# A change to a kernel

A Trainium2 kernel in raw Bass. Each change is traced through the code before it is run; then its result is given, and at the end why.

## The inputs

The reference program's inputs, by name, type and shape:

~~~text
L0_attn_u: float32 [8, 512, 128]
L0_attn_W_in: float32 [1064, 128]
L0_attn_conv_w: float32 [288, 1, 4]
L0_attn_conv_b: float32 [288]
L0_attn_dt_bias: float32 [8]
L0_attn_A_log: float32 [8]
L0_attn_D_param: float32 [8]
L0_attn_ln_gamma: float32 [256]
L0_attn_ln_beta: float32 [256]
L0_attn_W_gate: float32 [256, 256]
L0_attn_b_gate: float32 [256]
L0_attn_W_out: float32 [128, 512]
L0_ffn_shared_up: float32 [2, 64, 128]
L0_ffn_shared_down: float32 [2, 128, 64]
L0_ffn_routed_up: float32 [16, 64, 128]
L0_ffn_routed_down: float32 [16, 128, 64]
L0_ffn_router_w: float32 [16, 128]
L1_attn_Wq: float32 [128, 128]
L1_attn_bq: float32 [128]
L1_attn_Wk: float32 [128, 128]
L1_attn_bk: float32 [128]
L1_attn_Wv: float32 [128, 128]
L1_attn_bv: float32 [128]
L1_attn_Wo: float32 [128, 128]
L1_attn_bo: float32 [128]
L1_attn_g1: float32 [128]
L1_attn_b1: float32 [128]
L1_attn_W1: float32 [128, 512]
L1_attn_c1: float32 [512]
L1_attn_W2: float32 [512, 128]
L1_attn_c2: float32 [128]
L1_attn_g2: float32 [128]
L1_attn_b2: float32 [128]
L1_ffn_gate_w: float32 [8, 128]
L1_ffn_gate_b: float32 [8]
L1_ffn_w1: float32 [8, 512, 128]
L1_ffn_b1: float32 [8, 512]
L1_ffn_w2: float32 [8, 128, 512]
L1_ffn_b2: float32 [8, 128]
~~~

## The kernel

This version passes the check below. Parts that the changes do not touch are left out, as marked.

~~~python
from contextlib import ExitStack
import numpy as np
import concourse.bass as bass
from concourse import mybir
F32 = mybir.dt.float32
BF16 = mybir.dt.bfloat16
ALU = mybir.AluOpType
ACT = mybir.ActivationFunctionType
AXX = mybir.AxisListType.X
P = 128
BATCH, SEQ = 8, 512
TILES = SEQ // P
NT = BATCH * TILES
EPS = 1e-5
HEADS, HDIM, NSTATE, INNER, TAPS = 8, 32, 16, 256, 4
# ... lines 16 to 19 left out
GROUPS = 4
KEYS = 3 * WIN
FFN = 512
EXP1, EDIM1 = 8, 512
# ... lines 24 to 31 left out
    at, out = 0, {}
    for name, width in layout:
# ... lines 34 to 36 left out
def wait(eng, sem, value):
    if isinstance(value, int) and value <= 0:
        return
    eng.wait_ge(sem, value)
# ... lines 41 to 44 left out
def over_sequences(eng, body):
    body(0)
    with eng.Fori(1, BATCH) as n:
        body(n)
class Core:
    def __init__(self, nc, ctx):
        self.nc, self.ctx = nc, ctx
    def sb(self, name, shape, dt=F32):
        t = self.ctx.enter_context(self.nc.sbuf_tensor(name, shape, dt))
        return t
    def sem(self, name):
        return self.ctx.enter_context(self.nc.semaphore(name))
def norm_phase(nc, core, tag, x, x_loaded, w_small, n_small, n_exp, bias_row, logits, top8, xn_tokens):
    with ExitStack() as ctx:
        sb = lambda name, shape, dt=F32: ctx.enter_context(nc.sbuf_tensor(tag + name, shape, dt))
        sem = lambda name: ctx.enter_context(nc.semaphore(tag + name))
# ... lines 61 to 123 left out
            def _(pool):
                def sequence(n):
                    pool.wait_ge(mv_done, TILES * n + TILES)
                    wait(pool, xn_done, TILES * n)
                    nc.gpsimd.tensor_tensor(var_eps[:, :], mean_var[:, :, 1], core.eps[:, 0:TILES], ALU.add).then_inc(vareps_done, 1)
                    pool.wait_ge(vareps_done, n + 1)
                    nc.gpsimd.tensor_tensor(rstd[:, :], var_eps[:, :], core.minus_half[:, 0:TILES], ALU.pow).then_inc(rstd_done, 1)
                pool.wait_ge(core.params_in, core.params_count)
                over_sequences(pool, sequence)
# ... lines 133 to 154 left out
            def _(act):
                def sequence(n):
                    for c in range(TILES):
                        t = n * TILES + c
                        act.wait_ge(turned, t + 1)
                        wait(act, small_mm, t - TILES + 1)
                        nc.scalar.activation(xnT_tile[:, c, :], ps_turn[c % 2][:, 0:P], ACT.Copy).then_inc(xnT_done, 1)
                        nc.scalar.activation(core.xnT[:, bass.ds(t * P, P)], ps_turn[c % 2][:, 0:P], ACT.Copy).then_inc(xnT_done, 1)
                        if xn_tokens is not None:
                            nc.scalar.activation(xn_tokens[:, bass.ds(t * P, P)], xn[:, c, :], ACT.Copy).then_inc(xnT_done, 1)
                over_sequences(act, sequence)
def routing0_phase(nc, core, logits, top8, dt_bias, a_log):
    with ExitStack() as ctx:
        sb = lambda name, shape, dt=F32: ctx.enter_context(nc.sbuf_tensor("r0_" + name, shape, dt))
        sem = lambda name: ctx.enter_context(nc.semaphore("r0_" + name))
# ... lines 170 to 237 left out
            def _(act):
                act.wait_ge(dve_step, 1)
                nc.scalar.activation(one_plus[:, :, :], pre[:, :, :], ACT.Abs).then_inc(abs_done, 1)
                act.wait_ge(abs_done, 1)
                nc.scalar.activation(small_exp[:, :, :], one_plus[:, :, :], ACT.Exp, scale=-1.0).then_inc(act_ready, 1)
                nc.scalar.activation(a_exp[:, :], a_log, ACT.Exp).then_inc(act_ready, 1)
                act.wait_ge(dve_step, 2)
                nc.scalar.activation(shifted[:, :, :], shifted[:, :, :], ACT.Exp).then_inc(act_ready, 1)
                act.wait_ge(dve_step, 10)
                nc.scalar.activation(log_1p[:, :, :], one_plus[:, :, :], ACT.Ln).then_inc(act_ready, 1)
                act.wait_ge(sums_copied, 2)
                nc.scalar.activation(core.exp_cum[:, :, :], core.cum[:, :, :], ACT.Exp).then_inc(act_ready, 1)
                nc.scalar.activation(flat(core.exp_total), core.bank[1][:, 0:NT * HEADS], ACT.Exp).then_inc(act_ready, 1)
                nc.scalar.activation(core.w_end[:, :, :], core.w_end[:, :, :], ACT.Exp).then_inc(act_ready, 1)
            @block.tensor
            def _(pe):
                pe.wait_ge(decay_ready, 1)
                nc.tensor.matmul(core.bank[0][:, 0:NT * HEADS], core.upper[:, :], flat(decay), start=True, stop=True).then_inc(sums_ready, 1)
                nc.tensor.matmul(core.bank[1][:, 0:NT * HEADS], core.ones[:, :], flat(decay), start=True, stop=True).then_inc(sums_ready, 1)
def experts0_phase(nc, core, w_up, w_down):
    with ExitStack() as ctx:
        sb = lambda name, shape, dt=F32: ctx.enter_context(nc.sbuf_tensor("m0_" + name, shape, dt))
        sem = lambda name: ctx.enter_context(nc.semaphore("m0_" + name))
# ... lines 261 to 263 left out
        up_done, gelu_done, gates_in, spread_done, gated_done, down_done, added = (
# ... lines 265 to 270 left out
        with nc.Block() as block:
# ... lines 272 to 308 left out
            def _(act):
                def sequence(n):
                    for m in range(UPS):
                        act.wait_ge(up_done, n * UPS + m + 1)
                        if m == 0:
                            wait(act, down_done, (n - 1) * UPS + 1)
                            out = gated[:, 0, :]
                        else:
                            wait(act, gated_done, n * ROUTED + m - 2)
                            out = hidden[:, (m - 1) % 2, :]
                        nc.scalar.activation(out, ps_up[m % 3][:, :], ACT.Gelu).then_inc(gelu_done, 1)
                over_sequences(act, sequence)
            @block.gpsimd
            def _(pool):
                def sequence(n):
                    for m in range(1, UPS):
                        wait(pool, spread_done, n * ROUTED + m - 2)
                        nc.gpsimd.tensor_copy(
                            gates[:, (m - 1) % 2, :, :].rearrange("p c (e u) -> p c e u", e=2),
                            core.gates0[:, bass.ds(n * TILES, TILES), 2 * (m - 1):2 * m].unsqueeze(3).to_broadcast(
                                [P, TILES, 2, EDIM0])).then_inc(gates_in, 1)
                over_sequences(pool, sequence)
            @block.vector
            def _(dve):
                def add(n):
                    dve.wait_ge(down_done, (n + 1) * UPS)
                    here = core.x[:, bass.ds(n * SEQ, SEQ)]
# ... lines 336 to 347 left out
def skip_phase(nc, core, w_zx, w_out):
    with ExitStack() as ctx:
        sb = lambda name, shape, dt=F32: ctx.enter_context(nc.sbuf_tensor("sk_" + name, shape, dt))
        sem = lambda name: ctx.enter_context(nc.semaphore("sk_" + name))
        silu = sb("silu", [P, 2, SEQ])
        skip = sb("skip", [P, 2, SEQ])
        in_done, silu_done, skip_done, out_done, added = (
# ... lines 355 to 357 left out
        with nc.Block() as block:
# ... lines 359 to 382 left out
            def _(act):
                def sequence(n):
                    for k in range(2):
                        act.wait_ge(in_done, 4 * n + 2 * k + 1)
                        wait(act, skip_done, 2 * (n - 1) + k + 1)
                        nc.scalar.activation(silu[:, k, :], ps_in[2 * k][:, :], ACT.Silu).then_inc(silu_done, 1)
                over_sequences(act, sequence)
            @block.vector
            def _(dve):
                def add(n):
                    dve.wait_ge(out_done, n + 1)
                    here = core.x[:, bass.ds(n * SEQ, SEQ)]
                    nc.vector.tensor_tensor(here, ps_out[:, :], here, ALU.add).then_inc(added, 1)
                def sequence(n):
                    wait(dve, out_done, n)
# ... lines 398 to 405 left out
def conv_phase(nc, core, w_xbc, conv_w, conv_b):
    with ExitStack() as ctx:
        sb = lambda name, shape, dt=F32: ctx.enter_context(nc.sbuf_tensor("cv_" + name, shape, dt))
        sem = lambda name: ctx.enter_context(nc.semaphore("cv_" + name))
# ... lines 410 to 415 left out
        pads_zero, in_done, first_tap, taps_done, silu_done, turned, kept = (
            sem("pads_zero"), sem("in_done"), sem("first_tap"), sem("taps_done"), sem("silu_done"), sem("turned"), sem("kept"))
        ps_in = core.bank[0:3]
        ps_turn = core.bank[3:5]
        with nc.Block() as block:
            @block.tensor
            def _(pe):
                def project(n):
                    for m in range(3):
                        wait(pe, first_tap, 3 * (n - 1) + m + 1)
                        nc.tensor.matmul(ps_in[m][:, :], w_xbc[:, m * P:(m + 1) * P],
                                         core.xnT[:, bass.ds(n * SEQ, SEQ)], start=True, stop=True).then_inc(in_done, 1)
# ... lines 428 to 488 left out
def ssm_phase(nc, core, w_gate, w_out, gamma, beta, b_gate, d_param):
    with ExitStack() as ctx:
        sb = lambda name, shape, dt=F32: ctx.enter_context(nc.sbuf_tensor("ss_" + name, shape, dt))
        sem = lambda name: ctx.enter_context(nc.semaphore("ss_" + name))
# ... lines 493 to 516 left out
        s = type("Sems", (), {k: sem(k) for k in names.split()})
# ... lines 518 to 521 left out
        HALF = HEADS // 2
# ... lines 523 to 525 left out
        with nc.Block() as block:
            @block.gpsimd
            def _(pool):
                def prepare(n, c):
# ... lines 530 to 538 left out
                    wait(pool, s.y_done, t - 1)
# ... lines 540 to 557 left out
                def steps(n):
                    for c in range(TILES):
                        if live(n, c, 0):
                            prepare(n, c)
                        if live(n, c, 2):
                            root(*back(n, c, 2))
# ... lines 564 to 566 left out
            def _(pe):
# ... lines 568 to 603 left out
                def gate(n):
                    pe.wait_ge(s.yT_done, 2 * TILES * (n + 1))
                    pe.wait_ge(s.added, n + 1)
# ... lines 607 to 611 left out
                def out(n):
# ... lines 613 to 618 left out
                    last.then_inc(s.out_done, 1)
                def steps(n):
                    for c in range(TILES):
                        if live(n, c, 0):
                            chunk(n, c)
                        ready = c == TILES - 1 and live(n, 0, 1)
                        if ready:
                            gate(n - 1)
                        if live(n, c, 1):
                            outputs(*back(n, c, 1))
                        if ready:
                            out(n - 1)
                        if live(n, c, 3):
                            turn(*back(n, c, 3))
                pe.sem_inc(s.out_done, 1)
# ... lines 634 to 637 left out
            def _(act):
                def exponentials(n, c):
                    t = tile(n, c)
                    for half in range(2):
                        act.wait_ge(s.diff_done, 2 * t + half + 1)
                        here = mix[:, half * HALF:(half + 1) * HALF, :]
                        nc.scalar.activation(here, here, ACT.Exp).then_inc(s.exp_done, 1)
# ... lines 645 to 652 left out
                def squash(n):
                    act.wait_ge(s.out_done, n + 1)
# ... lines 655 to 658 left out
                def steps(n):
                    for c in range(TILES):
                        if live(n, c, 0):
                            exponentials(n, c)
                        if c == TILES - 1 and live(n, 0, 1):
                            squash(n - 1)
                        if live(n, c, 3):
                            keep(*back(n, c, 3))
# ... lines 667 to 670 left out
            def _(dve):
                dve.sem_inc(s.added, 1)
                nc.vector.tensor_scalar(half_bias[:, :], b_gate, 0.5, None, ALU.mult).then_inc(s.halves_ready, 1)
                nc.vector.tensor_scalar(half_out[:, :], w_out[:, 2 * P:4 * P], 0.5, None, ALU.mult).then_inc(s.halves_ready, 1)
                def differences(n, c):
                    t = tile(n, c)
                    for half in range(2):
                        wait(dve, s.weights_done, 2 * (t - 1) + half + 1)
                        dve.wait_ge(s.spread_done, 2 * t + half + 1)
                        here = core.cum[:, bass.ds(t, 1), half * HALF:(half + 1) * HALF].rearrange("p o h -> p (o h)")
                        nc.vector.tensor_tensor(mix[:, half * HALF:(half + 1) * HALF, :],
                                                ps_spread[half][:, :].rearrange("p (h t) -> p h t", h=HALF),
                                                here.unsqueeze(2).to_broadcast([P, HALF, P]), ALU.subtract).then_inc(s.diff_done, 1)
# ... lines 684 to 686 left out
                def update_state(n, c):
# ... lines 688 to 694 left out
                    nc.vector.tensor_tensor(new.rearrange("p (h d) -> p h d", h=HEADS), old.rearrange("p (h d) -> p h d", h=HEADS),
                                            fade.unsqueeze(2).to_broadcast([NSTATE, HEADS, HDIM]), ALU.mult).then_inc(s.scaled_done, 1)
                    dve.wait_ge(s.scaled_done, 2 * n + c)
                    nc.vector.tensor_tensor(new, ps_state[0:NSTATE, 0:INNER], new, ALU.add).then_inc(s.state_done, 1)
                def finish(n, c):
                    t = tile(n, c)
                    b = c % 2
                    here = y[:, b, :]
# ... lines 703 to 705 left out
                    if c:
                        fade = core.exp_cum[:, bass.ds(t, 1), :].rearrange("p o h -> p (o h)")
                        nc.vector.tensor_tensor(here.rearrange("p (h d) -> p h d", h=HEADS),
                                                ps_y[:, INNER:2 * INNER].rearrange("p (h d) -> p h d", h=HEADS),
                                                fade.unsqueeze(2).to_broadcast([P, HEADS, HDIM]), ALU.mult).then_inc(s.inter_done, 1)
                        dve.wait_ge(s.inter_done, 6 * n + 2 * c - 1)
                        nc.vector.tensor_tensor(here, here, x_d[:, b, :], ALU.add).then_inc(s.inter_done, 1)
                        dve.wait_ge(s.inter_done, 6 * n + 2 * c)
                        nc.vector.tensor_tensor(here, ps_y[:, 0:INNER], here, ALU.add).then_inc(s.y_free, 1)
                    else:
                        nc.vector.tensor_tensor(here, ps_y[:, 0:INNER], x_d[:, b, :], ALU.add).then_inc(s.y_free, 1)
                    dve.wait_ge(s.y_free, t + 1)
                    nc.vector.bn_stats(stats[:, b, :], here).then_inc(s.y_done, 1)
                    dve.wait_ge(s.y_done, t + 1)
# ... lines 720 to 743 left out
                def add(n):
                    dve.wait_ge(s.out_done, n + 2)
                    here = core.x[:, bass.ds(n * SEQ, SEQ)]
                    nc.vector.tensor_tensor(here, ps_out[:, :], here, ALU.add).then_inc(s.added, 1)
# ... lines 748 to 767 left out
def attention_phase(nc, core, wq, wk, wv, bq, bk, bv, head_mask, same_head, one_hot, key_mask):
    with ExitStack() as ctx:
        sb = lambda name, shape, dt=F32: ctx.enter_context(nc.sbuf_tensor("at_" + name, shape, dt))
        sem = lambda name: ctx.enter_context(nc.semaphore("at_" + name))
        STEPS = TILES * GROUPS
        BT = P // WIN
        RING = 4
# ... lines 775 to 788 left out
        s = type("Sems", (), {k: sem(k) for k in names.split()})
# ... lines 790 to 810 left out
        with nc.Block() as block:
            @block.gpsimd
            def _(pool):
                half = q_spread[:, 2:4, :, :, :]
                nc.gpsimd.memset(half.rearrange("p g b h q -> p (g b h q)"), 0.0).then_inc(s.cleared, 1)
                def repeat_tokens(n, j):
                    t = TILES * n + j
                    wait(pool, s.v_mm, t - TILES + 1 if isinstance(n, int) else TILES * (n - 1) + j + 1)
                    wait(pool, s.q_done, GROUPS * (t - 1))
                    nc.gpsimd.tensor_copy(x_rep[:, j * BT:(j + 1) * BT, :, :],
                                          core.xnT[:, bass.ds(t * P, P)].rearrange("p (b q) -> p b q", q=WIN)
                                          .unsqueeze(2).to_broadcast([P, BT, GROUPS, WIN])).then_inc(s.x_ready, 1)
                def spread_queries(n, j):
                    pool.wait_ge(s.q_rows_done, TILES * n + j + 1)
                    wait(pool, s.score_mm, STEPS * n + GROUPS * (j - 3))
                    pool.wait_ge(s.x_ready, min(TILES * n + j + 2, NT) if isinstance(n, int) else TILES * n + j + 2)
                    for g in range(GROUPS):
                        rows = slice(WIN * g, WIN * g + WIN)
                        all_heads = [WIN, BT, GROUPS, WIN]
                        wait(pool, s.q_done, GROUPS * (TILES * n + j) + g)
                        nc.gpsimd.tensor_tensor(
# ... lines 832 to 846 stand in the diff
                sp.dma_start(kT[:, :, :].rearrange("p g k -> p (g k)"), key_mask).then_inc(s.keys_in, 16)
            @block.tensor
            def _(pe):
                def keys_queries(n, j):
                    t = TILES * n + j
# ... lines 852 to 862 left out
                def scores(n, u):
# ... lines 864 to 866 left out
                    if g == 0:
                        pe.wait_ge(s.q_done, GROUPS * (TILES * n + j + 1))
# ... lines 869 to 896 left out
                def steps(n):
                    for u in range(STEPS):
                        if tile := tile_due(n, u, 0):
                            keys_queries(*tile)
                        if tile := tile_due(n, u, VALUES):
                            values(*tile)
                        if step := step_due(n, u, SCORES):
                            scores(*step)
                        if step := step_due(n, u, WEIGH):
                            weigh_values(*step)
# ... lines 907 to 910 left out
            def _(act):
                def keys_queries(n, j):
                    t = TILES * n + j
                    act.wait_ge(s.kq_mm, t + 1)
                    wait(act, s.score_mm, STEPS * n + GROUPS * (j - 2))
# ... lines 916 to 919 left out
                    wait(act, s.q_done, GROUPS * (t - 1))
                    nc.scalar.activation(q_rows[:, j % 2, :], ps_kq[:, P:2 * P], ACT.Identity, bias=bq).then_inc(s.q_rows_done, 1)
                def exponential(n, u):
                    act.wait_ge(s.diff_done, n * STEPS + u + 1)
                    here = probs[:, u % RING, :]
                    nc.scalar.activation(here, here, ACT.Exp).then_inc(s.exp_done, 1)
                def pack(n, j):
                    t = TILES * n + j
                    act.wait_ge(s.pv_mm, GROUPS * (t + 1))
# ... lines 929 to 936 left out
                def final(n, j):
                    t = TILES * n + j
                    act.wait_ge(s.attended_done, t + 2)
                    nc.scalar.activation(core.xnT[:, bass.ds(t * P, P)], attended[:, j % 2, :], ACT.Identity, bias=bv).then_inc(s.final_done, 1)
                def steps(n):
                    for u in range(STEPS):
                        if tile := tile_due(n, u, 0):
                            keys_queries(*tile)
                        if step := step_due(n, u, SCORES):
                            exponential(*step)
                        if tile := tile_due(n, u, PACK):
                            pack(*tile)
                        if tile := tile_due(n, u, FINAL):
                            final(*tile)
                act.sem_inc(s.final_done, 1)
                act.wait_ge(s.keys_in, 16)
                act.wait_ge(s.cleared, 2)
# ... lines 954 to 958 left out
            def _(dve):
                dve.wait_ge(core.params1_in, core.params1_count)
                nc.vector.memset(q_spread[:, 0:2, :, :, :].rearrange("p g b h q -> p (g b h q)"), 0.0).then_inc(s.cleared, 1)
                dve.wait_ge(s.cleared, 2)
# ... lines 963 to 966 left out
                nc.vector.tensor_copy(v_ones[:, :, WIN:], heads.to_broadcast([P, BLOCKS * GROUPS, WIN])).then_inc(s.set_up, 1)
                def values(n, j):
                    t = TILES * n + j
                    dve.wait_ge(s.v_mm, t + 1)
                    wait(dve, s.pv_mm, STEPS * n + GROUPS * (j - 2))
                    nc.vector.tensor_tensor(v_ones[:, j * STEPS:(j + 1) * STEPS, 0:WIN], ps_v[:, :].rearrange("k (a d) -> k a d", d=WIN),
                                            heads.to_broadcast([P, STEPS, WIN]), ALU.mult).then_inc(s.v_done, 1)
# ... lines 974 to 1000 left out
                def steps(n):
                    for u in range(STEPS):
                        if tile := tile_due(n, u, VALUES_OUT):
                            values(*tile)
                        if step := step_due(n, u, SCORES):
                            maximum(*step)
                        if step := step_due(n, u, TURN):
                            turn(*step)
                        if step := step_due(n, u, SCORES):
                            differences(*step)
                        if tile := tile_due(n, u, DIVIDE):
                            divide(*tile)
                over_sequences(dve, steps)
                steps(BATCH)
def mlp_phase(nc, core, wo, w_f1, w_f2, c1, bo, g1, b1, c2, g2, b2):
    with ExitStack() as ctx:
        sb = lambda name, shape, dt=F32: ctx.enter_context(nc.sbuf_tensor("ml_" + name, shape, dt))
        sem = lambda name: ctx.enter_context(nc.semaphore("ml_" + name))
# ... lines 1019 to 1032 left out
        s = type("Sems", (), {k: sem(k) for k in names.split()})
        raw_done, stats_done, mv_done, vareps_done, rstd_done, norm_done = (
            [sem(f"{k}{i}") for i in range(2)] for k in ("raw_done", "stats_done", "mv_done", "vareps_done", "rstd_done", "norm_done"))
# ... lines 1036 to 1039 left out
        here = lambda t, n: t[:, bass.ds(n * SEQ, SEQ)].rearrange("p (c d) -> p c d", c=TILES)
        with nc.Block() as block:
            @block.gpsimd
            def _(pool):
                def inputs(n):
                    wait(pool, s.wo_mm, n)
                    nc.gpsimd.tensor_copy(aT[:, :], core.xnT[:, bass.ds(n * SEQ, SEQ)]).then_inc(s.a_ready, 1)
                    wait(pool, raw_done[0], n)
                    nc.gpsimd.tensor_copy(base[:, :, :], here(core.xn2, n)).then_inc(s.base_part, 1)
# ... lines 1049 to 1072 left out
                def steps(n):
                    if live(n, 0, 0):
                        inputs(n)
                        root(n, 0)
                        scale_h(n)
                    if live(n, 0, 1):
                        root(n - 1, 1)
                        finish(n - 1)
# ... lines 1081 to 1109 left out
                def steps(n):
                    if live(n, 0, 0):
                        project(n)
                    if live(n, 0, 1):
                        mlp(n - 1)
# ... lines 1115 to 1117 left out
            def _(act):
                def steps(n):
                    act.wait_ge(s.turned, n + 1)
                    nc.scalar.activation(hT[:, :], ps_turn[:, :], ACT.Copy).then_inc(s.hT_done, 1)
                    wait(act, s.f2_mm, n)
                    for m in range(HID):
                        act.wait_ge(s.f1_mm, HID * n + m + 1)
                        nc.scalar.activation(hidden[:, m, :], ps_f1[m % 2][:, :], ACT.Gelu_apprx_tanh,
                                             bias=c1[:, m:m + 1]).then_inc(s.gelu_done, 1)
                over_sequences(act, steps)
            @block.vector
            def _(dve):
# ... lines 1130 to 1150 left out
                def second(n):
# ... lines 1152 to 1158 left out
                    nc.vector.tensor_tensor(here(core.x, n), here(core.x, n), raw[1][:, :, :], ALU.add).then_inc(s.added, 1)
                    dve.wait_ge(s.added, n + 1)
                def steps(n):
                    if live(n, 0, 0):
                        first(n)
                    if live(n, 0, 1):
# ... lines 1165 to 1171 stand in the diff
        at_w1, n_w1 = columns(W1)
        at_c1, n_c1 = columns(C1)
        at_r1, n_r1 = columns(R1)
        w1 = lsb("w1", [P, n_w1])
        c1 = lsb("c1", [P, n_c1 + GROUPS + 2 * WIN])
        r1 = lsb("r1", [P, n_r1])
        core.xn2 = lsb("xn2", [P, NT * P])
        logits = lsb("logits1", [P, NT, EXP1])
        top8 = lsb("top1", [P, NT, 8])
        core.params1_in, core.params1_count = lsem("params1_in"), 48
        W = lambda name: w1[:, at_w1[name][0]:at_w1[name][1]]
        C = lambda name: c1[:, at_c1[name][0]:at_c1[name][1]]
        R = lambda name: r1[:, at_r1[name][0]:at_r1[name][1]]
        with nc.Block() as block:
            @block.sync
            def _(sp):
                sp.dma_start(w1[:, :], ins["w1"]).then_inc(core.params1_in, 16)
# ... lines 1189 to 1200 stand in the diff
    key_mask = np.zeros((GROUPS, WIN, GROUPS, BLOCKS + 2, WIN), np.float32)
    for g in range(GROUPS):
        for which, r in enumerate([r for r in range(GROUPS) if r != g]):
            for blk in range(which, BLOCKS, 3):
                key_mask[r, :, g, blk] = np.where((key >= query) & (blk > 0), 0.0, -1e30)
                key_mask[r, :, g, blk + 2] = np.where((key <= query) & (blk < BLOCKS - 1), 0.0, -1e30)
    head_mask = ((channel[:, None] // AHD) % GROUPS == np.arange(GROUPS)) / np.sqrt(AHD)
# ... lines 1208 to 1221 left out
SLOTS = NT + EXP1 - 1
HID1 = EDIM1 // P
RING = 3
def places_phase(nc, core, logits, top8):
    with ExitStack() as ctx:
        sb = lambda name, shape, dt=F32: ctx.enter_context(nc.sbuf_tensor("pl_" + name, shape, dt))
        sem = lambda name: ctx.enter_context(nc.semaphore("pl_" + name))
# ... lines 1229 to 1232 left out
        before = sb("before", [P, EXP1, NT])
        over = sb("over", [P, EXP1, NT])
        tiles_of = sb("tiles_of", [P, EXP1])
        tiles_to = sb("tiles_to", [P, EXP1])
        start = sb("start", [P, EXP1])
        passed = sb("passed", [P, SLOTS, EXP1])
        slot_e = sb("slot_e", [P, SLOTS])
        place = sb("place", [P, NT])
        dve_step, chosen_done, counted = sem("dve_step"), sem("chosen_done"), sem("counted")
        flat = lambda t: t[:, :, :].rearrange("p a b -> p (a b)")
# ... lines 1243 to 1248 stand in the diff
            @block.vector
            def _(dve):
                count = [0]
                def step(ins):
                    count[0] += 1
# ... lines 1254 to 1259 stand in the diff
                nc.vector.scalar_tensor_tensor(flat(chosen), flat(order), 1.0, flat(chosen), ALU.is_le, ALU.mult).then_inc(chosen_done, 1)
                dve.wait_ge(counted, 2)
                step(nc.vector.tensor_copy(counts[:, :, :], core.bank[1][:, 0:NT * EXP1].rearrange("p (t e) -> p e t", e=EXP1)))
                scan(flat(before), core.restart32, flat(counts))
                step(tt(over[:, :, :], before[:, :, NT - 1:NT].to_broadcast([P, EXP1, NT]),
                        core.multiples.unsqueeze(1).to_broadcast([P, EXP1, NT]), ALU.is_gt))
                step(nc.vector.tensor_reduce(tiles_of[:, :], over[:, :, :], AXX, ALU.add))
                step(tt(before[:, :, :], before[:, :, :], counts[:, :, :], ALU.subtract))
                scan(tiles_to[:, :], core.ones[:, 0:EXP1], tiles_of[:, :])
                step(tt(start[:, :], tiles_to[:, :], tiles_of[:, :], ALU.subtract))
                step(nc.vector.tensor_scalar(start[:, :], start[:, :], float(P), None, ALU.mult))
                step(tt(before[:, :, :], before[:, :, :], start[:, :].unsqueeze(2).to_broadcast([P, EXP1, NT]), ALU.add))
                step(tt(order[:, :, :], core.bank[0][:, 0:NT * EXP1].rearrange("p (t e) -> p t e", e=EXP1),
                        before[:, :, :].rearrange("p e t -> p t e"), ALU.add))
                step(tt(order[:, :, :], order[:, :, :], chosen[:, :, :], ALU.mult))
                step(nc.vector.tensor_reduce(place[:, :], order[:, :, :], AXX, ALU.add))
                step(nc.vector.tensor_copy(core.place[:, :], place[:, :]))
                step(tt(passed[:, :, :], core.slot_numbers.unsqueeze(2).to_broadcast([P, SLOTS, EXP1]),
                        tiles_to[:, :].unsqueeze(1).to_broadcast([P, SLOTS, EXP1]), ALU.is_ge))
# ... lines 1279 to 1296 stand in the diff
        sem = lambda name: ctx.enter_context(nc.semaphore("e1_" + name))
        x = sb("x", [P, RING, P])
        xT = sb("xT", [P, RING, P])
        up = sb("up", [P, RING, EDIM1])
        hT = sb("hT", [P, RING, EDIM1])
        y = sb("y", [P, RING, P])
        names = "x_turned xT_done up_mm up_done up_turned hT_done down_mm y_done"
        s = type("Sems", (), {k: sem(k) for k in names.split()})
        x_in = [sem(f"x_in{u}") for u in range(RING)]
        y_out = [sem(f"y_out{u}") for u in range(RING)]
        ps_x, ps_up, ps_h, ps_y = core.bank[0], core.bank[1:4], core.bank[4:7], core.bank[7]
        ROUNDS = SLOTS // RING
        expert_of = lambda eng, slot: eng.value_load(core.slot_expert[0:1, bass.ds(slot, 1)], min_val=0, max_val=EXP1 - 1)
        def going(r, u, lag):
            return not isinstance(r, int) or 0 <= r * RING + u - lag < SLOTS
        def rounds(eng, body):
            body(0)
            body(1)
            with eng.Fori(2, ROUNDS) as r:
                body(r)
# ... lines 1317 to 1336 stand in the diff
                    slot = r * RING + u
                    pe.wait_ge(x_in[u], 16 * (r + 1))
                    wait(pe, s.xT_done, slot)
                    nc.tensor.transpose(ps_x[:, 0:P], x[:, u, :], core.ident).then_inc(s.x_turned, 1)
                def widen(r, u):
                    slot = r * RING + u
                    e = expert_of(pe, slot)
                    pe.wait_ge(s.xT_done, slot + 1)
                    wait(pe, s.up_done, slot - RING + 1)
                    nc.tensor.matmul(ps_up[u][:, :], xT[:, u, :], w_up[:, bass.ds(e * EDIM1, EDIM1)], start=True, stop=True).then_inc(s.up_mm, 1)
                def turn_up(r, u):
                    slot = r * RING + u
                    pe.wait_ge(s.up_done, slot + 1)
                    wait(pe, s.hT_done, slot - RING + 1)
# ... lines 1351 to 1353 left out
                def narrow(r, u):
                    slot = r * RING + u
                    e = expert_of(pe, slot)
                    pe.wait_ge(s.hT_done, slot + 1)
                    if not isinstance(slot, int) or slot:
                        pe.wait_ge(s.y_done, slot + 1)
                    for k in range(HID1):
                        last = nc.tensor.matmul(ps_y[:, 0:P], hT[:, u, k * P:(k + 1) * P], w_down[:, bass.ds((e * HID1 + k) * P, P)],
                                                start=(k == 0), stop=(k == HID1 - 1))
                    last.then_inc(s.down_mm, 1)
                def steps(r):
                    for u in range(RING):
# ... lines 1366 to 1371 stand in the diff
            def _(act):
                def steps(r):
                    for u in range(RING):
                        if going(r, u, 0):
                            slot = r * RING + u
                            act.wait_ge(s.x_turned, slot + 1)
                            wait(act, s.up_mm, slot - RING + 1)
                            nc.scalar.activation(xT[:, u, :], ps_x[:, 0:P], ACT.Copy).then_inc(s.xT_done, 1)
                        if going(r, u, 2):
                            q, v = r + (u - 2) // RING, (u - 2) % RING
                            slot = q * RING + v
                            act.wait_ge(s.up_turned, slot + 1)
                            wait(act, s.down_mm, slot - RING + 1)
                            nc.scalar.activation(hT[:, v, :], ps_h[v][:, :], ACT.Relu).then_inc(s.hT_done, 1)
                rounds(act, steps)
                steps(ROUNDS)
# ... lines 1388 to 1393 stand in the diff
                    dve.wait_ge(s.up_mm, slot + 1)
                    wait(dve, s.up_turned, slot - RING + 1)
                    nc.vector.tensor_tensor(up[:, u, :], ps_up[u][:, :], b_up[:, bass.ds(e * EDIM1, EDIM1)], ALU.add).then_inc(s.up_done, 1)
                def bias_down(r, u):
                    slot = r * RING + u
                    e = expert_of(dve, slot)
                    dve.wait_ge(s.down_mm, slot + 1)
                    if not isinstance(r, int) or r:
                        wait(dve, y_out[u], 16 * r)
                    nc.vector.tensor_tensor(y[:, u, :], ps_y[:, 0:P], b_down[:, bass.ds(e * P, P)], ALU.add).then_inc(s.y_done, 1)
                def steps(r):
                    for u in range(RING):
                        if going(r, u, 1):
                            bias_up(r + (u - 1) // RING, (u - 1) % RING)
                        if going(r, u, 3):
# ... lines 1409 to 1468 stand in the diff
    multiples = np.zeros(width)
    multiples[:NT] = np.arange(NT) * P
    return {
        "more_consts": np.concatenate([np.triu(np.ones((P, P)), 1), row(np.arange(width) % EXP1 != 0, width),
                                       row(np.arange(width) % NT != 0, width), row(multiples, width), row(np.arange(SLOTS), SLOTS)],
                                      1).astype(np.float32),
        "w_up1": a["L1_ffn_w1"].transpose(2, 0, 1).reshape(P, -1),
        "w_down1": a["L1_ffn_w2"].transpose(0, 2, 1).reshape(EXP1 * HID1, P, P).transpose(1, 0, 2).reshape(P, -1),
        "b_up1": a["L1_ffn_b1"].reshape(-1),
# ... lines 1478 to 1480 left out
def build(nc, ins, out, last_phase=99):
    with ExitStack() as ctx:
        core = Core(nc, ctx)
        sb, sem = core.sb, core.sem
        core.banks = ctx.enter_context(nc.psum_tensor("banks", [P, 8, 512], F32))
        core.bank = [core.banks[:, i, :] for i in range(8)]
        core.x = sb("x", [P, NT * P])
        core.xnT = sb("xnT", [P, NT * P])
# ... lines 1489 to 1492 left out
        c0 = sb("c0", [P, n_c0])
        r0 = sb("r0", [P, n_r0])
        consts = sb("consts", [P, 4 * P])
        core.ident, core.upper, core.ones = consts[:, 0:P], consts[:, P:2 * P], consts[:, 2 * P:3 * P]
        core.minus_half, core.eps = consts[:, 3 * P:3 * P + 64], consts[:, 3 * P + 64:4 * P]
# ... lines 1498 to 1504 stand in the diff
        R = lambda name: r0[:, at_r0[name][0]:at_r0[name][1]]
        x_rows = ins["x"].rearrange("b (c p) d -> p (b c) d", p=P)
        out_rows = out.rearrange("b (c p) d -> p (b c) d", p=P)
        def load_x(sp, n):
            sp.dma_start(core.x[:, n * SEQ:(n + 1) * SEQ].rearrange("p (c d) -> p c d", d=P),
                         x_rows[:, n * TILES:(n + 1) * TILES, :]).then_inc(x_in[min(n, 1)], 16)
        with nc.Block() as block:
            @block.sync
            def _(sp):
                load_x(sp, 0)
                sp.dma_start(consts[:, :], ins["consts"]).then_inc(core.params_in, 16)
                sp.dma_start(core.restart[:, :], ins["restart"]).then_inc(core.params_in, 16)
                sp.dma_start(c0[:, :], ins["c0"]).then_inc(core.params_in, 16)
                sp.dma_start(r0[:, :], ins["r0"].partition_broadcast(P)).then_inc(core.params_in, 16)
                sp.dma_start(w0[:, :], ins["w0"]).then_inc(core.params_in, 16)
                for n in range(1, BATCH):
                    load_x(sp, n)
        with ExitStack() as layer:
            lsb = lambda name, shape, dt=F32: layer.enter_context(nc.sbuf_tensor(name, shape, dt))
# ... lines 1524 to 1529 left out
            with ExitStack() as routing:
                logits = routing.enter_context(nc.sbuf_tensor("logits0", [P, NT, EXP0 + HEADS], F32))
                top8 = routing.enter_context(nc.sbuf_tensor("top0", [P, NT, 8], F32))
                norm_phase(nc, core, "n0_", core.x, x_in, W("w_small0"), EXP0 + HEADS, EXP0, None, logits, top8, None)
                routing0_phase(nc, core, logits, top8, R("dt_bias"), R("a_log"))
            if last_phase >= 1:
                experts0_phase(nc, core, W("w_up0"), W("w_down0"))
            if last_phase >= 2:
                skip_phase(nc, core, W("w_zx"), W("w_out"))
            if last_phase >= 3:
                core.x_tokens = lsb("x_tokens", [P, NT, INNER + NSTATE])
                core.b_rows = lsb("b_rows", [NSTATE, 2, NT * P])
# ... lines 1542 to 1548 stand in the diff
                for n in range(BATCH):
                    sp.dma_start(out_rows[:, n * TILES:(n + 1) * TILES, :],
                                 core.x[:, n * SEQ:(n + 1) * SEQ].rearrange("p (c d) -> p c d", d=P)).then_inc(out_done, 16)
                sp.wait_ge(out_done, 16 * BATCH)
def kernel(**inputs):
    import concourse.bacc as bacc
    from concourse.bass_utils import run_bass_kernel_spmd
    a = {k: np.asarray(v) for k, v in inputs.items()}
    def pack(layout, parts):
        cols, width = columns(layout)
# ... lines 1559 to 1593 left out
    ins = {k[3:]: nc.dram_tensor(k, v.shape, mybir.dt.from_np(v.dtype), kind="ExternalInput").ap() for k, v in arrays.items()}
# ... lines 1595 to 1598 left out
~~~

## The check

Each version is built for the chip and then run in the instruction-level simulator with its race detector on. The run must end, and the outputs must be finite and agree with the reference within bounds. A version can fail by a data race, a semaphore race, a deadlock, NaN or inf, wrong values, a read of memory that it has not written, or a refusal by the build. The simulator fills memory that was never written with NaN and refuses most reads of bytes that still belong to an earlier tile. The race detector takes semaphore waits and drains, with what follows from them, as order. Queue order serves between TensorE's matmuls and transposes, except in the row-tile case below; on another engine it does not order a compute instruction's write after an earlier compute instruction's read, whatever the distance. It also counts as data races, when nothing orders them, two engines on one PSUM bank and 32-partition quadrant, reads included; two matmuls from different row tiles of one tiling mode into one bank and quadrant; and two Pool instructions in which different Q7 cores both read or both write the same 16 partitions, the cores being counted from each operand's start partition. A wait on an engine's compute instruction covers its earlier compute instructions. Most reads of SBUF or PSUM bytes last written under another tensor's name are refused, padding included.

## Change 1, to the kernel above

~~~diff
--- before.py
+++ after.py
@@ -832,15 +832,24 @@
                             q_spread[rows, g, j * BT:(j + 1) * BT, :, :],
                             q_rows[rows, j % 2, :].rearrange("p (b q) -> p b q", q=WIN).unsqueeze(2).to_broadcast(all_heads),
                             head_mask[rows, :].unsqueeze(1).unsqueeze(3).to_broadcast(all_heads), ALU.mult).then_inc(s.q_done, 1)
+                SENDING = 4
                 def steps(n):
                     for j in range(TILES):
+                        if isinstance(n, int) and n < SENDING:
+                            if n == 0 and j == 0:
+                                pool.wait_ge(core.cleared, 16)
+                            for i in range(NT // (SENDING * TILES)):
+                                scatter_tile(nc, core, (n * TILES + j) * NT // (SENDING * TILES) + i)
                         if live(n, j, 0):
                             repeat_tokens(n, j)
                         if live(n, j, 1):
                             if isinstance(n, int) and n == 0 and j == 1:
                                 pool.wait_ge(s.set_up, 5)
                             spread_queries(*back(n, j, 1))
-                over_sequences(pool, steps)
+                for n in range(SENDING):
+                    steps(n)
+                with pool.Fori(SENDING, BATCH) as n:
+                    steps(n)
                 spread_queries(BATCH - 1, TILES - 1)
             @block.sync
             def _(sp):
@@ -1165,7 +1174,7 @@
                         second(n - 1)
                 over_sequences(dve, steps)
                 steps(BATCH)
-def layer1(nc, core, ins, last_phase):
+def layer1(nc, core, ins, out_rows):
     with ExitStack() as layer:
         lsb = lambda name, shape, dt=F32: layer.enter_context(nc.sbuf_tensor(name, shape, dt))
         lsem = lambda name: layer.enter_context(nc.semaphore(name))
@@ -1189,12 +1198,15 @@
                 sp.dma_start(c1[:, :], ins["c1"]).then_inc(core.params1_in, 16)
                 sp.dma_start(r1[:, :], ins["r1"].partition_broadcast(P)).then_inc(core.params1_in, 16)
                 sp.wait_ge(core.params1_in, 48)
+        routing1(nc, core, ins, layer, logits, top8)
         norm_phase(nc, core, "n1_", core.x, None, W("w_small1"), EXP1, EXP1, R("gate_b"), logits, top8, core.xn2)
+        places_phase(nc, core, logits, top8)
         attention_phase(nc, core, W("wq"), W("wk"), W("wv"), C("bq"), C("bk"), C("bv"), c1[:, n_c1:n_c1 + GROUPS],
                         c1[:, n_c1 + GROUPS:n_c1 + GROUPS + WIN], c1[:, n_c1 + GROUPS + WIN:], ins["key_mask"])
+        experts1_load(nc, core, ins, layer)
         mlp_phase(nc, core, W("wo"), W("w_f1"), W("w_f2"), C("c1"), R("bo"), R("g1"), R("b1"), R("c2"), R("g2"), R("b2"))
-        if last_phase >= 6:
-            experts1(nc, core, ins, layer, logits, top8)
+        experts1_phase(nc, core, core.sorted_x, core.sorted_y, *core.expert_weights)
+        gather_phase(nc, core, out_rows)
 def layer1_arrays(a, pack, slices):
     channel = np.arange(P)
     query, key = np.arange(WIN)[:, None], np.arange(WIN)[None, :]
@@ -1243,6 +1255,7 @@
         with nc.Block() as block:
             @block.tensor
             def _(pe):
+                pe.wait_ge(core.more_in, 16)
                 pe.wait_ge(chosen_done, 1)
                 nc.tensor.matmul(core.bank[0][:, 0:NT * EXP1], core.strict, flat(chosen), start=True, stop=True).then_inc(counted, 1)
                 nc.tensor.matmul(core.bank[1][:, 0:NT * EXP1], core.ones, flat(chosen), start=True, stop=True).then_inc(counted, 1)
@@ -1254,6 +1267,7 @@
                     ins.then_inc(dve_step, 1)
                     dve.wait_ge(dve_step, count[0])
                 tt = nc.vector.tensor_tensor
+                dve.wait_ge(core.more_in, 16)
                 scan = lambda out, keep, data: step(nc.vector.tensor_tensor_scan(out, keep, data, 0.0, ALU.mult, ALU.add))
                 step(tt(chosen[:, :, :], logits[:, :, :], top8[:, :, 0:1].to_broadcast(E), ALU.is_equal))
                 scan(flat(order), core.restart8, flat(chosen))
@@ -1279,18 +1293,6 @@
                 step(nc.vector.tensor_reduce(slot_e[:, :], passed[:, :, :], AXX, ALU.add))
                 step(nc.vector.tensor_scalar(slot_e[:, :], slot_e[:, :], float(EXP1 - 1), None, ALU.min))
                 step(nc.vector.tensor_copy(core.slot_expert[:, :], slot_e[:, :]))
-def scatter_phase(nc, core, sorted_x):
-    with ExitStack() as ctx:
-        scattered = ctx.enter_context(nc.semaphore("scattered"))
-        with nc.Block() as block:
-            @block.gpsimd
-            def _(pool):
-                pool.wait_ge(core.cleared, 16)
-                for t in range(NT):
-                    nc.gpsimd.indirect_dma_start(
-                        out=sorted_x, out_offset=bass.IndirectOffsetOnAxis(ap=core.place[:, t:t + 1], axis=0),
-                        in_=core.xn2[:, t * P:(t + 1) * P], in_offset=None).then_inc(scattered, 16)
-                pool.wait_ge(scattered, 16 * NT)
 def experts1_phase(nc, core, sorted_x, sorted_y, w_up, w_down, b_up, b_down):
     with ExitStack() as ctx:
         sb = lambda name, shape, dt=F32: ctx.enter_context(nc.sbuf_tensor("e1_" + name, shape, dt))
@@ -1317,20 +1319,24 @@
         with nc.Block() as block:
             @block.sync
             def _(sp):
+                sp.wait_ge(core.scattered, 16 * NT)
                 def steps(r):
                     for u in range(RING):
                         if going(r, u, 0):
                             slot = r * RING + u
                             wait(sp, s.x_turned, slot - RING + 1)
                             sp.dma_start(x[:, u, :], sorted_x[bass.ds(slot * P, P), :]).then_inc(x_in[u], 16)
-                        if going(r, u, RING):
-                            slot = (r - 1) * RING + u
-                            sp.wait_ge(s.y_done, slot + 2)
-                            sp.dma_start(sorted_y[bass.ds(slot * P, P), :], y[:, u, :]).then_inc(y_out[u], 16)
                 rounds(sp, steps)
-                steps(ROUNDS)
+            @block.gpsimd
+            def _(pool):
+                def steps(r):
+                    for u in range(RING):
+                        slot = r * RING + u
+                        pool.wait_ge(s.y_done, slot + 2)
+                        pool.dma_start(sorted_y[bass.ds(slot * P, P), :], y[:, u, :]).then_inc(y_out[u], 16)
+                rounds(pool, steps)
                 for u in range(RING):
-                    sp.wait_ge(y_out[u], 16 * ROUNDS)
+                    pool.wait_ge(y_out[u], 16 * ROUNDS)
             @block.tensor
             def _(pe):
                 def turn(r, u):
@@ -1366,6 +1372,7 @@
                         for lag, what in ((0, turn), (1, widen), (2, turn_up), (3, narrow)):
                             if going(r, u, lag):
                                 what(r + (u - lag) // RING, (u - lag) % RING)
+                pe.wait_ge(core.experts_in, 16 * 4)
                 rounds(pe, steps)
                 steps(ROUNDS)
             @block.scalar
@@ -1388,6 +1395,7 @@
             @block.vector
             def _(dve):
                 dve.sem_inc(s.y_done, 1)
+                dve.wait_ge(core.experts_in, 16 * 4)
                 def bias_up(r, u):
                     slot = r * RING + u
                     e = expert_of(dve, slot)
@@ -1409,60 +1417,72 @@
                             bias_down(r - 1, u)
                 rounds(dve, steps)
                 steps(ROUNDS)
-def gather_phase(nc, core, sorted_y):
+def gather_phase(nc, core, out_rows):
     with ExitStack() as ctx:
         gathered = [ctx.enter_context(nc.semaphore(f"gathered{n}")) for n in range(BATCH)]
+        added, out_done = ctx.enter_context(nc.semaphore("added")), ctx.enter_context(nc.semaphore("out_done"))
         with nc.Block() as block:
             @block.gpsimd
             def _(pool):
                 for t in range(NT):
                     nc.gpsimd.indirect_dma_start(
-                        out=core.xn2[:, t * P:(t + 1) * P], out_offset=None, in_=sorted_y,
+                        out=core.xn2[:, t * P:(t + 1) * P], out_offset=None, in_=core.sorted_y,
                         in_offset=bass.IndirectOffsetOnAxis(ap=core.place[:, t:t + 1], axis=0)).then_inc(gathered[t // TILES], 16)
             @block.vector
             def _(dve):
                 for n in range(BATCH):
                     here = slice(n * SEQ, (n + 1) * SEQ)
                     dve.wait_ge(gathered[n], 16 * TILES)
-                    nc.vector.tensor_tensor(core.x[:, here], core.x[:, here], core.xn2[:, here], ALU.add)
-def experts1(nc, core, ins, layer, logits, top8):
+                    nc.vector.tensor_tensor(core.x[:, here], core.x[:, here], core.xn2[:, here], ALU.add).then_inc(added, 1)
+            @block.sync
+            def _(sp):
+                for n in range(BATCH):
+                    sp.wait_ge(added, n + 1)
+                    sp.dma_start(out_rows[:, n * TILES:(n + 1) * TILES, :],
+                                 core.x[:, n * SEQ:(n + 1) * SEQ].rearrange("p (c d) -> p c d", d=P)).then_inc(out_done, 16)
+                sp.wait_ge(out_done, 16 * BATCH)
+def routing1(nc, core, ins, layer, logits, top8):
     lsb = lambda name, shape, dt=F32: layer.enter_context(nc.sbuf_tensor(name, shape, dt))
-    w_up = lsb("w_up1", [P, EXP1 * EDIM1])
-    w_down = lsb("w_down1", [P, EXP1 * EDIM1])
-    b_up = lsb("b_up1", [P, EXP1 * EDIM1])
-    b_down = lsb("b_down1", [P, EXP1 * P])
     more = lsb("more_consts", [P, P + 3 * NT * EXP1 + SLOTS])
     zeros = lsb("zeros", [P, P])
     core.place = lsb("place", [P, NT], mybir.dt.uint32)
     core.slot_expert = lsb("slot_expert", [P, SLOTS], mybir.dt.int32)
-    loaded, zero_set = layer.enter_context(nc.semaphore("experts_in")), layer.enter_context(nc.semaphore("zero_set"))
+    core.more_in, zero_set = layer.enter_context(nc.semaphore("more_in")), layer.enter_context(nc.semaphore("zero_set"))
     core.cleared = layer.enter_context(nc.semaphore("cleared"))
-    sorted_x = nc.dram_tensor("sorted_x", (SLOTS * P, P), F32, kind="Internal").ap()
-    sorted_y = nc.dram_tensor("sorted_y", (SLOTS * P, P), F32, kind="Internal").ap()
+    core.scattered = layer.enter_context(nc.semaphore("scattered"))
+    core.sorted_x = nc.dram_tensor("sorted_x", (SLOTS * P, P), F32, kind="Internal").ap()
+    core.sorted_y = nc.dram_tensor("sorted_y", (SLOTS * P, P), F32, kind="Internal").ap()
     with nc.Block() as block:
         @block.vector
         def _(dve):
             nc.vector.memset(zeros[:, :], 0.0).then_inc(zero_set, 1)
         @block.sync
         def _(sp):
-            sp.dma_start(more[:, :], ins["more_consts"]).then_inc(loaded, 16)
+            sp.dma_start(more[:, :], ins["more_consts"]).then_inc(core.more_in, 16)
             sp.wait_ge(zero_set, 1)
-            sp.dma_start(sorted_x.rearrange("(s p) d -> p s d", p=P), zeros[:, :].unsqueeze(1).to_broadcast([P, SLOTS, P])).then_inc(core.cleared, 16)
-            sp.dma_start(w_up[:, :], ins["w_up1"]).then_inc(loaded, 16)
-            sp.dma_start(w_down[:, :], ins["w_down1"]).then_inc(loaded, 16)
-            sp.dma_start(b_up[:, :], ins["b_up1"].partition_broadcast(P)).then_inc(loaded, 16)
-            sp.dma_start(b_down[:, :], ins["b_down1"].partition_broadcast(P)).then_inc(loaded, 16)
-            sp.wait_ge(loaded, 80)
+            sp.dma_start(core.sorted_x.rearrange("(s p) d -> p s d", p=P),
+                         zeros[:, :].unsqueeze(1).to_broadcast([P, SLOTS, P])).then_inc(core.cleared, 16)
     core.strict = more[:, 0:P]
     width = NT * EXP1
     core.restart8 = more[:, P:P + width]
     core.restart32 = more[:, P + width:P + 2 * width]
     core.multiples = more[:, P + 2 * width:P + 2 * width + NT]
     core.slot_numbers = more[:, P + 3 * width:P + 3 * width + SLOTS]
-    places_phase(nc, core, logits, top8)
-    scatter_phase(nc, core, sorted_x)
-    experts1_phase(nc, core, sorted_x, sorted_y, w_up, w_down, b_up, b_down)
-    gather_phase(nc, core, sorted_y)
+def scatter_tile(nc, core, t):
+    nc.gpsimd.indirect_dma_start(
+        out=core.sorted_x, out_offset=bass.IndirectOffsetOnAxis(ap=core.place[:, t:t + 1], axis=0),
+        in_=core.xn2[:, t * P:(t + 1) * P], in_offset=None).then_inc(core.scattered, 16)
+def experts1_load(nc, core, ins, layer):
+    lsb = lambda name, shape, dt=F32: layer.enter_context(nc.sbuf_tensor(name, shape, dt))
+    widths = {"w_up1": EXP1 * EDIM1, "w_down1": EXP1 * EDIM1, "b_up1": EXP1 * EDIM1, "b_down1": EXP1 * P}
+    core.expert_weights = [lsb(name, [P, width]) for name, width in widths.items()]
+    core.experts_in = layer.enter_context(nc.semaphore("experts_in"))
+    with nc.Block() as block:
+        @block.sync
+        def _(sp):
+            for name, to in zip(widths, core.expert_weights):
+                source = ins[name].partition_broadcast(P) if name.startswith("b_") else ins[name]
+                sp.dma_start(to[:, :], source).then_inc(core.experts_in, 16)
 def experts1_arrays(a):
     row = lambda v, n: np.broadcast_to(np.asarray(v, np.float32), (P, n))
     width = NT * EXP1
@@ -1498,7 +1518,7 @@
         core.spare = sb("spare", [P, 1])
         core.restart = sb("restart", [P, NT * EXP0])
         x_in = [sem("x_in_first"), sem("x_in_rest")]
-        core.params_in, out_done = sem("params_in"), sem("out_done")
+        core.params_in, out_done = sem("params_in"), sem("x_out_done")
         core.params_count = 16 * 5
         W = lambda name: w0[:, at_w0[name][0]:at_w0[name][1]]
         C = lambda name: c0[:, at_c0[name][0]:at_c0[name][1]]
@@ -1542,7 +1562,8 @@
                 conv_phase(nc, core, W("w_xbc"), C("conv_w"), C("conv_b"))
                 ssm_phase(nc, core, W("w_gate"), W("w_out"), C("gamma"), C("beta"), C("b_gate"), R("d_param"))
         if last_phase >= 4:
-            layer1(nc, core, ins, last_phase)
+            layer1(nc, core, ins, out_rows)
+            return
         with nc.Block() as block:
             @block.sync
             def _(sp):
~~~

### Trace

1. The hunks, in order.
- Attention, Pool: `SENDING = 4`; `steps(0..3)` unrolled, `Fori(4, BATCH)`; `scatter_tile` before `repeat_tokens`; wait on `core.cleared`.
- `layer1`: takes `out_rows`; new order `routing1`, `norm_phase`, `places_phase`, `attention_phase`, `experts1_load`, `mlp_phase`, `experts1_phase`, `gather_phase`.
- `places_phase`: PE and DVE wait `core.more_in >= 16`.
- `scatter_phase` removed, with its waits `cleared >= 16` and `scattered >= 16*NT`.
- `experts1_phase`: SP waits `core.scattered`; `sorted_y` stores move from SP to Pool; PE and DVE wait `experts_in >= 64`.
- `gather_phase`: semaphores `added`, `out_done`; output stores from `core.x` on SP.
- `routing1`: `more`, `zeros`, `place`, `slot_expert`, `more_in`, `scattered`, now allocated before attention; no closing wait.
- `experts1_load`: four weight tensors allocated before `mlp_phase`; no closing wait.
- `build`: semaphore renamed `x_out_done`; `return` after `layer1`.

2. Scatter indices. NT = 32 and NT // 16 = 2, so the index is `(n*4+j)*32 // 16 + i` = 2(4n+j)+i. n=0, j=0 gives 0, 1; n=1, j=2 gives 12, 13; n=3, j=3 gives 30, 31. Each tile goes once, and `scattered` ends at 512 = 16·NT, the value SP waits for. After the loop Pool calls `spread_queries(BATCH - 1, TILES - 1)`, not `steps(BATCH)`, so no extra scatter occurs. Only the full count is waited for, so no partial sum can meet it.

3. What the scatter reads and writes. `core.xn2` is written by ACT in `norm_phase` (`xn_tokens`), `core.place` by DVE in `places_phase`. Both blocks end before attention. The kernel puts no semaphore between phases for engine instructions, so block ends carry that order; the same `place` write stood one block end before the old scatter. The zero fill of `sorted_x` is covered by `pool.wait_ge(core.cleared, 16)` at n=0, j=0, ahead of the first scatter. `core.cleared` is distinct from attention's `s.cleared`, whose name carries the `at_` prefix. Does anything overwrite `xn2` while scatters are in flight? Printed attention code writes `core.xnT`, and mlp only reads `here(core.xn2, n)`. The next writer is the gather. Its order: `scattered >= 512` on SP, `x` loads, `x_in`, PE, DVE `y_done`, Pool waits, then Pool's gather. That chain is made of waits.

4. Unrolling with integer n = 1, 2, 3. `repeat_tokens`: `t - TILES + 1` for n=2, j=1 is 9−3 = 6; the symbolic branch gives 4·1+1+1 = 6. `x_ready`: `min(4n+j+2, 32)` for n=3, j=3 is 17, uncapped, equal to the symbolic value. `score_mm`: 16n+4(j−3) for `back(1,0,1)` = (0,3) is 0 and is skipped; larger values are positive. `live` and `back` are left out; integer n is already passed to them as 0 and BATCH in other phases. The scatters wait on no attention semaphore, so they add no cycle. They sit between Pool compute instructions and touch none of `x_rep`, `q_spread`, `q_rows`.

5. `more`. The removed `sp.wait_ge(loaded, 80)` covered it; now PE and DVE each wait `more_in >= 16` before `core.strict`, `restart8`, `restart32`, `multiples`, `slot_numbers`. One DMA, one count. `zeros` is read by the fill DMA after `zero_set >= 1` and is never rewritten; it lives for the whole layer. `logits` and `top8` come from `norm_phase`, which still precedes `places_phase`. `core.bank[0]` and `[1]` are read by DVE in places before attention's block begins.

6. Do the DMAs in `routing1` land on bytes still in use? `more`, `zeros`, `place`, `slot_expert` are allocated after `top8`, in space freed by layer 0, whose blocks have ended; the `w1` block closes with `params1_in >= 48`. `norm_phase` tensors are allocated while these live, so the in-flight writes cannot meet them.

7. Do the weight DMAs in `experts1_load` land on attention's freed tensors too early? They are issued in a block after attention's block end. Attention's own DMA into `kT` is waited for (`act.wait_ge(s.keys_in, 16)`). The scatters read only `xn2` and `place`, which are layer tensors. Readers: PE reads `w_up`, `w_down` after `pe.wait_ge(core.experts_in, 64)`, placed before `rounds(pe, steps)`; DVE reads `b_up`, `b_down` after its own wait of 64. Four DMAs give exactly 64, the only value waited for.

8. SBUF space. The weights take 4096·4 = 16 KiB three times plus 4 KiB, 52 KiB per partition, now live through `mlp_phase`. During attention the growth is `more` (128+768+39)·4 = 3740 B, `zeros` 512 B, `place` 128 B, `slot_expert` 156 B, 4536 B in all. Fixed: `x`, `xnT`, `xn2` 16 KiB each, `consts` 2 KiB, `logits1` and `top1` 1 KiB each. The Trainium skill, in SBUF — State Buffer, gives about 208 KiB usable per partition. Known items in mlp add to about 109 KiB; `w0`, `w1`, `r0`, `r1` and the mlp and attention tensors are sized in lines left out, so the total cannot be formed. This stays an open risk.

9. The `sorted_y` stores on Pool. SLOTS = 39, ROUNDS = 13. `rounds` runs r = 0, 1, then 2..12, slots 0..38, the same set SP stored with lag RING plus `steps(ROUNDS)`. `y_done` starts at 1 by `dve.sem_inc`; `bias_down` of slot s brings it to s+2. Slot 0 waits 2, slot 20 waits 22, slot 38 waits 40, the final value. Reuse of `y[:, u, :]`: DVE waits `y_out[u] >= 16*r` before round r. Store r+1 on ring u cannot be issued before `bias_down` r+1, which follows that wait, so one DMA at a time is in flight per semaphore. The final count is 16·13 = 208, as Pool waits. A plain SBUF-to-DRAM copy with no transpose is legal from GpSimd according to the Trainium skill's DMA: Bandwidth & Descriptors; its warning about DVE holding the shared port concerns stalls, not results. The destination offset is register-based from r = 2; how the builder treats that on the Pool queue is not printed.

10. SP loads without the stores. `going(r,u,0)` holds for slots 0..38 and fails for r = 13, so dropping `steps(ROUNDS)` loses no load. The removed `y_done` waits were not what guarded `x[:, u, :]`: `wait(sp, s.x_turned, slot - RING + 1)` does, slot 3 waiting 1, slot 38 waiting 36. `x_in[u]` for round r+1 is issued only after the transpose that waited 16(r+1).

11. Gather and output. The gather reads `sorted_y` on Pool after Pool's `y_out[u] >= 208`. DVE add n waits `gathered[n] >= 64`, increments `added` to n+1; SP store n waits n+1 and reads only slice n, which later adds do not write. `sp.wait_ge(out_done, 128)` closes the run. The names `added`, `out_done`, `cleared`, `scattered` are unprefixed; phase semaphores carry prefixes, and the build's own is renamed `x_out_done`. That one goes unused after `return`, which exits the stack normally.

12. Weighing. No printed line shows an unordered access, an unmet count or an ambiguous wait. Open risks, in order met: the build refusing for space in mlp or attention (step 8), or for the register-offset Pool store or the scatter's semaphore now spanning blocks and a Pool loop; neither follows from printed code. The riskiest new access is the weight load running under `mlp_phase`, closed by `wait_ge(core.experts_in, 16 * 4)` on PE and DVE; next the scatter, closed by `sp.wait_ge(core.scattered, 16 * NT)`. The forecast is a pass.

Verdict before the run: it passes the check (chance of passing: 69 in 100).

### Result

The version failed with a data race.

~~~text
RaceCondition: Serialization hazard (Pool instruction with Q7 core 2 reading SBUF partitions 32-47 then Pool instruction with Q7 core 0 reading SBUF partitions 32-47): the earlier instruction completes at semaphore $171 >= 64 and engine Pool has only waited for $171 >= 0 when the current instruction issues; two Q7 cores both reading, or both writing, the same 16 SBUF partitions at the same time can corrupt data and hang the Pool engine (seen on trn2 hardware). Make the Pool engine wait for the earlier instruction's completion before it issues the current one.
Earlier instruction:
I-3343 :  PL DMACopy out=[dt.float32@sorted_x_set:[[128, 4992], [1, 128]]] in=[dt.float32@xn2_set+384:[[4096, 128], [1, 128]], dt.uint32@place_set+3:[[32, 128], [1, 1]], R[Pool_last_index_3341]] queue=qPoolDynamic mode=Copy oob_is_err=True cce_op=AluOpType.bypass single_packet=False ant_dge_precooked=False  update:S[scattered]+=16
Current instruction:
I-3350 :  PL TensorTensor wait:S[at_q_done]>=1 out=[dt.float32@at_q_spread_set+264192:[[8192, 32], [1, 512]]] in=[dt.float32@at_q_rows_set+8192:[[256, 32], [32, 4], [0, 4], [1, 32]], dt.float32@c1_set+2407:[[75, 32], [0, 4], [1, 4], [0, 32]]] op=AluOpType.mult  update:S[at_q_done]++1
~~~

## Trying a fix

The earlier instruction is `scatter_tile` for t = 3 (`xn2` offset 384, `place` offset 3). It is the fourth scatter, so it completes at `scattered` 64, and Pool has waited for 0 of it. The current one is `spread_queries(0, 0)` with g = 1: `at_q_rows` offset 8192 over rows of 256 is partition 32. Its core 0 therefore reads partitions 32-47, where core 2 reads for the scatter. The change's loop puts tiles 0 to 3 ahead of this call at n = 0, j = 1, and `wait(pool, s.q_done, 1)` covers no DMA. Step 4 called this placement harmless. The reverse order is open too: the g = 3 instruction precedes the next scatters, and the `q_done` wait in `repeat_tokens` comes after those. Both directions need a Pool wait. Waits beside the scatters keep them spread through attention, and leave `repeat_tokens`, which starts at partition 0, free of the new `scattered` wait.

~~~diff
--- before.py
+++ after.py
@@ -839,4 +839,5 @@
                             if n == 0 and j == 0:
                                 pool.wait_ge(core.cleared, 16)
+                            wait(pool, s.q_done, GROUPS * (TILES * n + j - 1))
                             for i in range(NT // (SENDING * TILES)):
                                 scatter_tile(nc, core, (n * TILES + j) * NT // (SENDING * TILES) + i)
@@ -846,4 +847,6 @@
                             if isinstance(n, int) and n == 0 and j == 1:
                                 pool.wait_ge(s.set_up, 5)
+                            if isinstance(n, int) and n < SENDING:
+                                pool.wait_ge(core.scattered, 16 * (TILES * n + j + 1) * NT // (SENDING * TILES))
                             spread_queries(*back(n, j, 1))
                 for n in range(SENDING):
~~~

At t = 4n+j, 2(t+1) scatters are issued, so the wait is for 32(t+1): 64 at n = 0, j = 1 and 512 at n = 3, j = 3, each the full count so far. The queries issued before step t's scatters total 4(t-1), the value now awaited on `q_done`, so neither wait can deadlock. The build already got through. What remains is a second fault later, in the overlapped weight load or the Pool stores of `sorted_y`. Chance of passing: 77 in 100.

The patched version passed the check.

The run confirms that both waits together clear the fault, with all counts met; it did not test either alone, and the patched version was not run on a chip. The patch cures the fault. Its `q_done` wait has the value that `repeat_tokens` awaits anyway, only earlier. What goes is the overlap of scatters with query spreads; the g = 0 group starts at partition 0, so the `scattered` wait could follow it.

## Why change 1 failed

The rule comes from the check: two Pool instructions in which different Q7 cores both read, or both write, the same 16 partitions need a Pool wait or an explicit drain between them, with cores counted from each operand's start partition. It holds for two reads, and whatever tensors they name.

Before the change the waits on `x_ready` and `q_done` covered the Pool neighbours in attention, and the scatters had their own block, ending in `pool.wait_ge(scattered, 16 * NT)`. The hazard is real on trn2, where the message reports corruption and hangs; a chip was not run.

The trace in hindsight. Step 4 stood at the right place and closed it wrongly: "They sit between Pool compute instructions and touch none of `x_rep`, `q_spread`, `q_rows`." It assumed that a conflict needs a shared tensor, while the check's rule for Pool goes by partitions and cores.

The printed `rows = slice(WIN * g, WIN * g + WIN)` shows operands that start off partition 0 for g ≥ 1. The `q_done` wait before the groups and the `x_ready` wait before each spread hinted that Pool neighbours needed waits. Step 1 listed the removed `scattered >= 16*NT` wait, but steps 2 and 3 replaced it only for SP, not for Pool.

Step 12's "No printed line shows an unordered access" is therefore false. Its claim that `sp.wait_ge(core.scattered, 16 * NT)` closes the scatter holds for SP's loads, not for Pool's spreads in attention. The counts of steps 2, 9 and 10 hold on recount; step 8's items for mlp come to about 108 KiB, not 109. The risks left open, SBUF space, the register-offset Pool store and the scatter's semaphore spanning blocks and a Pool loop, did not show in the run of the patched version, which keeps all three.

To carry over. When a Pool instruction, an indirect DMA issued from Pool included, is moved among other Pool instructions, compare the start partitions of what it reads with those of what its neighbours read, and likewise for what they write, whatever tensors they name. Where different Q7 cores would both read, or both write, the same 16 partitions, Pool needs a wait or an explicit drain that covers the earlier instruction's completion, whichever of the two comes first.
